# A change to a kernel

A Trainium2 kernel in raw Bass. Each change is traced through the code before it is run; then its result is given, and at the end why.

## The inputs

From the reference program:

~~~python
kernel_name = 'mk_adj_resnorm_d2_adj_r2_251bb5'
~~~

The reference program's inputs, by name, type and shape:

~~~text
x: float32 [64, 128, 256]
adj: float32 [64, 128, 128]
L0_gnn_W: float32 [256, 512]
L1_gnn_W1: float32 [512, 256]
L1_gnn_b1: float32 [512]
L1_gnn_gamma: float32 [512]
L1_gnn_beta: float32 [512]
L1_gnn_W2: float32 [256, 512]
L1_gnn_b2: float32 [256]
~~~

## The kernel

This version passes the check below. Lines that stand in the diff are not repeated here, as marked.

~~~python
import concourse.bass as bass
from concourse import mybir
from contextlib import ExitStack
def gnn_hypergraph_kernel(nc: bass.Bass, x: bass.AP, adj: bass.AP, gnn_w: bass.AP, w1: bass.AP,
                          b1: bass.AP, gamma: bass.AP, beta: bass.AP, w2: bass.AP, b2: bass.AP,
                          out: bass.AP):
    fp32 = mybir.dt.float32
    fp32r = mybir.dt.float32r
    bf16 = mybir.dt.bfloat16
    ALU = mybir.AluOpType
    ACT = mybir.ActivationFunctionType
    AX = mybir.AxisListType
    GRAPHS, P, D = x.shape
    HID = w1.shape[0]
    KD = D // P
    KH = HID // P
    PAIRS = GRAPHS // 2
    EPS_DEG = 1e-6
    EPS_LN = 1e-5
    TINY = 1.17549435e-38
    STAT = D + 2
    x_d = x.rearrange("(n g) p d -> n p g d", g=2)
    adj_d = adj.rearrange("(n g) p e -> n p g e", g=2)
    out_d = out.rearrange("(n g) p d -> n p g d", g=2)
    ctx = ExitStack()
    with ctx:
        def sb(name, shape, dt=fp32):
            return ctx.enter_context(nc.sbuf_tensor(name, shape, dt))
        def sem(name):
            return ctx.enter_context(nc.semaphore(name))
        ident = sb("ident", [P, P])
        ident_ones = sb("ident_ones", [P, P + 2], bf16)
        ones_col = sb("ones_col", [P, 2])
        hid_mean = sb("hid_mean", [P, P])
        minus_half = sb("minus_half", [P, 2])
        floors = sb("floors", [P, 4])
        w0_raw = sb("w0_raw", [P, D // P, 2 * D])
        w1_raw = sb("w1_raw", [P, KH, D])
        w2_raw = sb("w2_raw", [P, D // P, HID])
        wab = [sb(f"wab_{part}", [P, KD, 2 * D], fp32r) for part in ("high", "low")]
        w1t = [sb(f"w1t_{part}", [P, KD, HID], fp32r) for part in ("high", "low")]
        w2t = sb("w2t", [P, KH, D])
        w2g = sb("w2g", [P, KH, D + 2])
        w2c = [sb(f"w2c_{part}", [P, KH, D + 2], fp32r) for part in ("high", "low")]
        b1_col = sb("b1_col", [P, KH])
        gamma_col = sb("gamma_col", [P, KH])
        beta_col = sb("beta_col", [P, KH])
        beta_wide = sb("beta_wide", [P, KH, P])
        b2_rows = sb("b2_rows", [P, D])
        b2_half = sb("b2_half", [P, D])
        beta_w2 = sb("beta_w2", [P, D])
        x_sb = sb("x_sb", [P, 2, 2, D])
        adj_sb = sb("adj_sb", [P, 2, 2, P])
        hub_sb = sb("hub_sb", [P, 2, 2, P])
        sums = sb("sums", [P, 4])
        safe = sb("safe", [P, 4])
        recips = sb("recips", [P, 4])
        dn = sb("dn", [P, 2])
        picked = sb("picked", [P, 2, P])
# ... lines 60 to 73 stand in the diff
        veps1 = sb("veps1", [P, 2])
        rstd1 = sb("rstd1", [P, 2])
        x1 = sb("x1", [P, 2, D])
        x1_b2 = sb("x1_b2", [P, 2, 2, D])
        u_t = [sb(f"u_t_{part}", [P, KD, 2, P], fp32r) for part in ("high", "low")]
        h = sb("h", [P, KH, 2, P])
        h_split = [sb(f"h_{part}", [P, KH, 2, P], fp32r) for part in ("high", "low")]
        h_sq = sb("h_sq", [P, KH, 2, P])
        h_sq2 = sb("h_sq2", [P, KH // 2, 2, P])
        h_sq1 = sb("h_sq1", [P, 2, P])
        hsum = sb("hsum", [P, 2, 2])
        mean_sq = sb("mean_sq", [P, 2])
        var_h = sb("var_h", [P, 2])
# ... lines 87 to 92 stand in the diff
        veps2 = sb("veps2", [P, 2])
        rstd2 = sb("rstd2", [P, 2, 2])
        shift2 = sb("shift2", [P, 2, 2])
        out_sb = sb("out_sb", [P, 2, 2, D])
        bank = [ctx.enter_context(nc.psum_tensor(f"bank{i}", [P, 512], fp32)) for i in range(8)]
        ps_adj_t = bank[0][:, 0:2 * P]
        ps_edn_t = bank[0][:, 2 * P:4 * P]
        ps_edges_t = bank[1][:, 0:2 * (P + 2)].rearrange("p (g e) -> p g e", g=2)
        ps_g = bank[5][:, 0:2 * P]
# ... lines 102 to 109 stand in the diff
        s_consts = sem("consts")
        s_rows = sem("rows_ready")
        s_w_ps = [sem(f"w{i}_turned") for i in range(3)]
        s_w_hi = [sem(f"w{i}_high_ready") for i in range(3)]
        s_w_lo = [sem(f"w{i}_low_ready") for i in range(3)]
        s_w2t = sem("w2t_ready")
        s_w2g = sem("w2g_ready")
        s_beta_ps = sem("beta_in_psum")
        s_mean_ps = sem("mean_in_psum")
        s_beta_w2 = sem("beta_w2_ready")
        s_centred = sem("w2_centred")
        s_x_in = [sem(f"x_in{i}") for i in range(2)]
        s_adj_in = [sem(f"adj_in{i}") for i in range(2)]
        s_stored = [sem(f"stored{i}") for i in range(2)]
        s_sums = sem("sums_ready")
        s_safe = sem("safe_ready")
        s_recips = sem("recips_ready")
# ... lines 127 to 143 stand in the diff
        s_stats1 = sem("stats1_ready")
        s_mv1 = sem("mv1_ready")
        s_veps1 = sem("veps1_ready")
        s_rstd1 = sem("rstd1_ready")
        s_x1 = sem("x1_ready")
        s_x1_b2 = sem("x1_b2_ready")
        s_u_ps = sem("u_in_psum")
        s_u_hi = sem("u_t_high_ready")
        s_u_t = sem("u_t_ready")
        s_z_ps = sem("z_in_psum")
        s_h = sem("h_ready")
        s_h_hi = sem("h_high_ready")
        s_h_lo = sem("h_low_ready")
        s_h_sq = sem("h_sq_ready")
        s_h_sq2 = sem("h_sq2_ready")
        s_h_sq1 = sem("h_sq1_ready")
        s_q_ps = sem("q_in_psum")
        s_hsum = sem("hsum_ready")
        s_mean_sq = sem("mean_sq_ready")
        s_var_h = sem("var_h_ready")
# ... lines 164 to 169 stand in the diff
        s_mv2 = sem("mv2_ready")
        s_veps2 = sem("veps2_ready")
        s_rstd2 = sem("rstd2_ready")
        s_shift2 = sem("shift2_ready")
        s_out = sem("out_ready")
        HIGH, LOW = 0, 1
        PASSES = ((HIGH, HIGH), (HIGH, LOW), (LOW, HIGH))
        H_ORDER = [[(HIGH, 0), (HIGH, 1), (LOW, 0), (LOW, 1)], [(HIGH, 2), (HIGH, 3)], [(LOW, 2), (LOW, 3)]]
        def nth(i, c, per=1, k=0):
            return 2 * per * i + (per * c + k + 1)
        def loads(i, c):
            return 16 * i + 16 * (c // 2 + 1)
        def run(eng, step):
            for t in range(4):
                step(0, t)
            with eng.Fori(2, PAIRS // 2 - 2) as i:
                step(i, 0)
                step(i, 1)
            for t in range(PAIRS - 4, PAIRS + 3):
                step(0, t)
        def is_step(i, c, t):
# ... lines 191 to 196 stand in the diff
        @block.sync
        def _(sp):
# ... lines 199 to 205 stand in the diff
                    sp.dma_start(hub_sb[:, slot, g], row).then_inc(s_adj_in[slot], 16)
            def load_x(i, c):
                slot = c % 2
                if later(i, c, 2):
                    sp.wait_ge(s_pre1, nth(i, c - 2, 2, 1))
                sp.dma_start(x_sb[:, slot], x_d[2 * i + c]).then_inc(s_x_in[slot], 16)
            load_x(0, 0)
            sp.dma_start(w0_raw[:, :, :], gnn_w.rearrange("(b p) f -> p b f", p=P)).then_inc(s_w_in[0], 16)
            load_adj(0, 0)
            sp.dma_start(w1_raw[:, :, :], w1.rearrange("(b p) f -> p b f", p=P)).then_inc(s_w_in[1], 16)
            load_x(0, 1)
            load_adj(0, 1)
            with nc.allow_non_contiguous_dma(reason="three vectors of 512, once"):
                for col, vec in ((b1_col, b1), (gamma_col, gamma), (beta_col, beta)):
                    sp.dma_start(col[:, :], vec.rearrange("(k p) -> p k", p=P)).then_inc(s_vectors_in, 16)
            sp.dma_start(b2_rows[:, :], b2.rearrange("(a d) -> a d", a=1).to_broadcast([P, D])).then_inc(s_vectors_in, 16)
            sp.dma_start(w2_raw[:, :, :], w2.rearrange("(b p) f -> p b f", p=P)).then_inc(s_w_in[2], 16)
            load_adj(0, 2)
            def step(i, c):
                if live(i, c + 3):
                    load_adj(i, c + 3)
                if live(i, c - 3):
                    sp.wait_ge(s_out, nth(i, c - 3, 2, 1))
                    sp.dma_start(out_d[2 * i + (c - 3)], out_sb[:, (c - 3) % 2]).then_inc(s_stored[(c - 3) % 2], 16)
                if live(i, c + 2):
                    load_x(i, c + 2)
            run(sp, step)
            for slot in range(2):
                sp.wait_ge(s_stored[slot], 16 * (PAIRS // 2))
        @block.gpsimd
        def _(pool):
            nc.gpsimd.memset(ident[:, :], 0.0).then_inc(s_consts, 1)
            nc.gpsimd.memset(ident_ones[:, 0:P], 0.0).then_inc(s_consts, 1)
            nc.gpsimd.memset(ones_col[:, :], 1.0).then_inc(s_consts, 1)
            nc.gpsimd.memset(ident_ones[:, P:P + 2], 1.0).then_inc(s_consts, 1)
            nc.gpsimd.memset(hid_mean[:, :], 1.0 / HID).then_inc(s_consts, 1)
            nc.gpsimd.memset(minus_half[:, :], -0.5).then_inc(s_consts, 1)
            nc.gpsimd.memset(floors[:, 0:2], EPS_DEG).then_inc(s_consts, 1)
            nc.gpsimd.memset(floors[:, 2:4], TINY).then_inc(s_consts, 1)
            nc.gpsimd.memset(w2g[:, :, D:D + 2], 1.0).then_inc(s_consts, 1)
            pool.wait_ge(s_consts, 9)
            for m in (ident, ident_ones):
                nc.gpsimd.affine_select(out=m[:, 0:P], in_=m[:, 0:P], compare_op=ALU.not_equal, fill=1.0,
                                        base=0, pattern=[[-1, P]], channel_multiplier=1).then_inc(s_consts, 1)
            pool.wait_ge(s_consts, 11)
            pool.wait_ge(s_rows, 1)
# ... lines 252 to 269 stand in the diff
                    pool.wait_ge(s_x1, nth(i, c, 2, 1))
                    if later(i, c, 2):
                        pool.wait_ge(s_pre2, nth(i, c - 2, 2, 1))
                    for g in range(2):
                        nc.gpsimd.tensor_tensor(x1_b2[:, c % 2, g], x1[:, g], b2_half[:, :], ALU.add)\
                            .then_inc(s_x1_b2, 1)
            run(pool, step)
        @block.scalar
# ... lines 278 to 285 stand in the diff
                    nc.scalar.activation(w2t[:, 2 * j:2 * j + 2], bank[6 + j][:, :], ACT.Copy).then_inc(s_w2t, 1)
                act.wait_ge(s_w2t, 2)
                for k in range(KH):
                    nc.scalar.activation(w2g[:, k, 0:D], w2t[:, k, :], ACT.Copy, scale=gamma_col[:, k:k + 1])\
                        .then_inc(s_w2g, 1)
            def copy_x_t(i, c):
                act.wait_ge(s_x_ps, nth(i, c))
                nc.scalar.activation(x_t[HIGH][:, :], ps_x_t[:, :], ACT.Copy).then_inc(s_x_hi, 1)
            def high_parts(n, parts, banks):
                for k in range(KD):
                    act.wait_ge(s_w_ps[n], k + 1)
                    nc.scalar.activation(parts[HIGH][:, k], banks[k][:, :], ACT.Copy).then_inc(s_w_hi[n], 1)
            def step(i, c):
# ... lines 299 to 330 stand in the diff
                        act.wait_ge(s_stored[(c - 3) % 2], loads(i, c - 5))
                    for g in range(2):
# ... lines 333 to 341 stand in the diff
        @block.vector
        def _(dve):
            def low_part(parts, full, s_high, s_low, value):
                dve.wait_ge(s_high, value)
                nc.vector.tensor_tensor(parts[LOW][:, :], full, parts[HIGH][:, :].bitcast(fp32), ALU.subtract)\
                    .then_inc(s_low, 1)
            def low_parts(n, parts, banks):
                for k in range(KD):
                    dve.wait_ge(s_w_hi[n], k + 1)
                    nc.vector.tensor_tensor(parts[LOW][:, k], banks[k][:, :], parts[HIGH][:, k].bitcast(fp32),
                                            ALU.subtract).then_inc(s_w_lo[n], 1)
            def centre_w2():
                dve.wait_ge(s_beta_ps, 1)
                nc.vector.tensor_copy(beta_w2[:, :], bank[7][:, 0:D]).then_inc(s_beta_w2, 1)
                dve.wait_ge(s_mean_ps, 1)
                nc.vector.tensor_tensor(w2g[:, :, 0:D], w2g[:, :, 0:D],
                                        bank[6][:, 0:D].unsqueeze(1).to_broadcast([P, KH, D]), ALU.subtract)\
                    .then_inc(s_centred, 1)
                dve.wait_ge(s_centred, 1)
                dve.wait_ge(s_consts, 11)
                nc.vector.tensor_copy(w2c[HIGH][:, :], w2g[:, :]).then_inc(s_w_hi[2], 1)
                low_part(w2c, w2g[:, :], s_w_hi[2], s_w_lo[2], 1)
            def prepare(i, c):
                slot = c % 2
                a = adj_sb[:, slot]
                dve.wait_ge(s_adj_in[slot], 3 * loads(i, c))
                nc.vector.tensor_reduce(sums[:, 0:2], a, AX.X, ALU.add).then_inc(s_sums, 1)
                for g in range(2):
                    nc.vector.scalar_tensor_tensor(
                        out=picked[:, g], in0=adj_sb[:, slot, g], scalar=0.0, in1=hub_sb[:, slot, g],
                        op0=ALU.not_equal, op1=ALU.mult, accum_out=sums[:, 2 + g:3 + g]).then_inc(s_sums, 1)
                if later(i, c, 1):
                    dve.wait_ge(s_adj_ps, nth(i, c - 1))
                nc.vector.tensor_scalar(edges[:, :], a, 0.0, None, ALU.not_equal).then_inc(s_prep, 1)
# ... lines 376 to 387 stand in the diff
            def invert_counts(i, c):
                dve.wait_ge(s_adj_ps, nth(i, c))
# ... lines 390 to 400 stand in the diff
                    nc.vector.bn_stats(stats[:, g], pre[:, g]).then_inc(s_stats, 1)
                dve.wait_ge(s_stats, nth(i, c, 2, 1))
            def merge(i, c, stats, mv, veps, s_mv, s_veps):
                for g in range(2):
                    nc.vector.bn_aggr(mv[:, g], stats[:, g]).then_inc(s_mv, 1)
                dve.wait_ge(s_mv, nth(i, c, 2, 1))
                nc.vector.tensor_scalar(veps[:, :], mv[:, :, 1], EPS_LN, None, ALU.add).then_inc(s_veps, 1)
            def low_h(i, c, b):
                dve.wait_ge(s_h_hi, nth(i, c, 2, b))
# ... lines 410 to 424 stand in the diff
                    low_parts(1, w1t, ps_z)
                if live(i, c + 1):
                    prepare(i, c + 1)
                if live(i, c - 3):
                    dve.wait_ge(s_rstd2, nth(i, c - 3))
                    nc.vector.scalar_tensor_tensor(out=shift2[:, (c - 3) % 2], in0=mv2[:, :, 0], scalar=-1.0,
                                                   in1=rstd2[:, (c - 3) % 2],
                                                   op0=ALU.mult, op1=ALU.mult).then_inc(s_shift2, 1)
                if live(i, c):
                    dve.wait_ge(s_x_in[c % 2], loads(i, c))
                    for g in range(2):
                        dve.wait_ge(s_p_ps, nth(i, c, 2, g))
# ... lines 437 to 459 stand in the diff
                        dve.wait_ge(s_x1_b2, nth(i, c - 1, 2, 1))
# ... lines 461 to 472 stand in the diff
                        nc.vector.tensor_copy(hsum[:, g], ps_q[g][:, D:D + 3:2]).then_inc(s_hsum, 1)
# ... lines 474 to 482 stand in the diff
                    dve.wait_ge(s_var_h, nth(i, c - 1))
                    nc.vector.tensor_scalar(veps_h[:, :], var_h[:, :], 0.0, EPS_LN, ALU.max, ALU.add).then_inc(s_veps_h, 1)
                if is_step(i, c, 0):
                    centre_w2()
            dve.wait_ge(s_consts, 11)
            prepare(0, 0)
# ... lines 489 to 495 stand in the diff
                .then_inc(s_rows, 1)
            run(dve, step)
        @block.tensor
        def _(pe):
            mm = nc.tensor.matmul
            pe.wait_ge(s_consts, 11)
            def turn_weights(n, jobs):
                pe.wait_ge(s_w_in[n], 16)
                for dst, blocks in jobs:
                    for b, src in enumerate(blocks):
                        last = nc.tensor.transpose(dst[:, b * P:(b + 1) * P], src, ident[:, :])
                    last.then_inc(s_w_ps[n], 1)
            def turn_w0():
                turn_weights(0, [(ps_y[k], [w0_raw[:, b, f * D + k * P:f * D + (k + 1) * P]
                                            for f in range(2) for b in range(D // P)]) for k in range(KD)])
            def turn_w1():
                turn_weights(1, [(ps_z[k], [w1_raw[:, b, k * P:(k + 1) * P] for b in range(KH)]) for k in range(KD)])
            def turn_w2():
                pe.wait_ge(s_w_lo[1], KD)
                turn_weights(2, [(bank[6 + j], [w2_raw[:, b, k * P:(k + 1) * P] for k in (2 * j, 2 * j + 1)
                                            for b in range(D // P)]) for j in range(2)])
            def reduce_w2():
                pe.wait_ge(s_rows, 2)
                pe.wait_ge(s_w2g, KH)
                for k in range(KH):
                    last = mm(bank[7][:, 0:D], beta_wide[:, k, :], w2t[:, k, :], start=(k == 0), stop=(k == KH - 1))
                last.then_inc(s_beta_ps, 1)
                for k in range(KH):
                    last = mm(bank[6][:, 0:D], hid_mean[:, :], w2g[:, k, 0:D], start=(k == 0), stop=(k == KH - 1))
                last.then_inc(s_mean_ps, 1)
            def turn_x(i, c):
                slot = c % 2
                pe.wait_ge(s_x_in[slot], loads(i, c))
                if later(i, c, 1):
                    pe.wait_ge(s_x_t, nth(i, c - 1))
                if later(i, c, 3):
                    pe.wait_ge(s_pre2, nth(i, c - 3, 2, 1))
                for g in range(2):
                    for k in range(KD):
                        last = nc.tensor.transpose(ps_x_t[:, (g * KD + k) * P:(g * KD + k + 1) * P],
# ... lines 536 to 557 stand in the diff
                    pe.wait_ge(s_x_t, nth(i, c))
# ... lines 559 to 570 stand in the diff
                    for g in range(2):
# ... lines 572 to 603 stand in the diff
                if live(i, c - 1):
                    if is_step(i, c, 1):
                        pe.wait_ge(s_w_lo[2], 1)
                    for order in H_ORDER:
                        for g in range(2):
                            if g == 1 and order is H_ORDER[0]:
                                pe.wait_ge(s_h, nth(i, c - 1, KH, KH - 1))
                            for part, m in order:
                                if g == 0 and m % 2 == 0:
                                    pe.wait_ge((s_h_hi, s_h_lo)[part], nth(i, c - 1, 2, m // 2))
                                for other in ((HIGH, LOW) if part == HIGH else (HIGH,)):
                                    mm(ps_q[g][:, 0:D + 2], h_split[part][:, m, g, :], w2c[other][:, m, :],
                                       start=((part, m, other) == (HIGH, 0, HIGH)), stop=((part, m) == H_ORDER[-1][-1]))
                if live(i, c):
                    pe.wait_ge(s_g, nth(i, c))
                    for g in range(2):
                        pe.wait_ge(s_x1, nth(i, c, 2, g))
                        for k in range(KD):
                            last = mm(ps_u_t[:, (k * 2 + g) * P:(k * 2 + g + 1) * P], x1[:, g, k * P:(k + 1) * P],
                                      g_sb[:, c % 2, g, :], start=True, stop=True)
                    last.then_inc(s_u_ps, 1)
                if live(i, c - 1):
                    pe.wait_ge(s_h_sq1, nth(i, c - 1))
                    for g in range(2):
                        last = mm(ps_q[g][:, STAT:STAT + 1], h_sq1[:, g, :], ones_col[:, 0:1], start=True, stop=True)
                    last.then_inc(s_q_ps, 1)
            turn_w0()
            turn_x(0, 0)
            turn_adj(0, 0)
            turn_w1()
            pe.wait_ge(s_w_lo[0], KD)
            run(pe, step)
_INS = ['x', 'adj', 'L0_gnn_W', 'L1_gnn_W1', 'L1_gnn_b1', 'L1_gnn_gamma', 'L1_gnn_beta', 'L1_gnn_W2', 'L1_gnn_b2']
_OUTS = [((64, 128, 256), 'float32')]
def kernel(**inputs):
    import numpy as _np
    import concourse.bacc as _bacc
    from concourse import mybir as _mybir
    from concourse.bass_utils import run_bass_kernel_spmd as _run
    nc = _bacc.Bacc("TRN2", target_bir_lowering=False, num_devices=1)
    arrays, args = {}, []
    for name in _INS:
        a = _np.ascontiguousarray(inputs[name])
        arrays[f"in_{name}_dram"] = a
        args.append(nc.dram_tensor(f"in_{name}_dram", a.shape, _mybir.dt.from_np(a.dtype), kind="ExternalInput").ap())
    for i, (shape, dtype) in enumerate(_OUTS):
        dt = _mybir.dt.from_np(_np.dtype(dtype))
        args.append(nc.dram_tensor(f"out_{i}_dram", shape, dt, kind="ExternalOutput").ap())
    gnn_hypergraph_kernel(nc, *args)
    r = _run(nc, [arrays], core_ids=[0])
    got = tuple(r.results[0][f"out_{i}_dram"] for i in range(len(_OUTS)))
    return got[0]
~~~

## The check

Each version is built for the chip and then run in the instruction-level simulator with its race detector on. The run must end, and the outputs must be finite and agree with the reference within bounds. A version can fail by a data race, a semaphore race, a deadlock, NaN or inf, wrong values, a read of memory that it has not written, or a refusal by the build. The simulator fills memory that was never written with NaN and refuses most reads of bytes that still belong to an earlier tile.

## Change 1, to the kernel above

~~~diff
--- before.py
+++ after.py
@@ -60,14 +60,16 @@
         edges = sb("edges", [P, 2, P], bf16)
         adj_n = sb("adj_n", [P, 2, P])
         edges_dn = sb("edges_dn", [P, 2, P])
-        adj_t = sb("adj_t", [P, 2, 2, P])
+        adj_t = sb("adj_t", [P, 2, P])
+        adj_t_split = [sb(f"adj_t_{part}", [P, 2, 2, P], fp32r) for part in ("high", "low")]
         edges_dn_t = sb("edges_dn_t", [P, 2, P])
         counts = sb("counts", [P, 2])
         be = sb("be", [P, 2])
         edges_be_t = sb("edges_be_t", [P, 2, P])
         g_sb = sb("g_sb", [P, 2, 2, P])
+        g_split = [sb(f"g_{part}", [P, 2, 2, P], fp32r) for part in ("high", "low")]
         x_t = [sb(f"x_t_{part}", [P, 2, KD, P], fp32r) for part in ("high", "low")]
-        yb_sb = sb("yb_sb", [P, 2, D])
+        yb = [sb(f"yb_{part}", [P, 2, D], fp32r) for part in ("high", "low")]
         pre1 = sb("pre1", [P, 2, D])
         stats1 = sb("stats1", [P, 2, 6])
         mv1 = sb("mv1", [P, 2, 2])
@@ -87,6 +89,7 @@
         veps_h = sb("veps_h", [P, 2])
         rstd_h = sb("rstd_h", [P, 2])
         q_sb = sb("q_sb", [P, 2, D])
+        q_split = [sb(f"q_{part}", [P, 2, D], fp32r) for part in ("high", "low")]
         pre2 = sb("pre2", [P, 2, 2, D])
         stats2 = sb("stats2", [P, 2, 6])
         mv2 = sb("mv2", [P, 2, 2])
@@ -102,8 +105,9 @@
         ps_x_t = bank[2]
         ps_y = [bank[3], bank[4]]
         ps_u_t = bank[5]
-        ps_f = bank[2]
+        ps_f = [bank[3][:, D:2 * D], bank[4][:, D:2 * D]]
         ps_z = [bank[6], bank[7]]
+        ps_z_last = [bank[0], bank[2]]
         ps_q = [bank[6], bank[7]]
         s_w_in = [sem(f"w{i}_in") for i in range(3)]
         s_vectors_in = sem("vectors_in")
@@ -127,17 +131,23 @@
         s_dn = sem("dn_ready")
         s_prep = sem("prep_ready")
         s_adj_ps = sem("adj_transposed")
+        s_adj_n = sem("adj_n_ready")
         s_adj_t = sem("adj_t_ready")
+        s_adj_hi = sem("adj_t_high_ready")
+        s_adj_lo = sem("adj_t_low_ready")
         s_edn_t = sem("edges_dn_t_ready")
         s_counts = sem("counts_ready")
         s_be = sem("be_ready")
         s_ebe_t = sem("edges_be_t_ready")
         s_g_ps = sem("g_in_psum")
         s_g = sem("g_ready")
+        s_g_hi = sem("g_high_ready")
+        s_g_lo = sem("g_low_ready")
         s_x_ps = sem("x_transposed")
         s_x_hi = sem("x_t_high_ready")
         s_x_t = sem("x_t_ready")
         s_y_ps = sem("y_in_psum")
+        s_yb_hi = sem("yb_high_ready")
         s_yb = sem("yb_ready")
         s_p_ps = sem("p_in_psum")
         s_pre1 = sem("pre1_ready")
@@ -164,6 +174,8 @@
         s_veps_h = sem("veps_h_ready")
         s_rstd_h = sem("rstd_h_ready")
         s_q = sem("q_ready")
+        s_q_hi = sem("q_high_ready")
+        s_q_lo = sem("q_low_ready")
         s_f_ps = sem("f_in_psum")
         s_pre2 = sem("pre2_ready")
         s_stats2 = sem("stats2_ready")
@@ -191,6 +203,8 @@
             return isinstance(i, int) and c == t
         def live(i, c):
             return not isinstance(i, int) or 0 <= c < PAIRS
+        def z_banks(i, c):
+            return ps_z_last if is_step(i, c, PAIRS - 1) else ps_z
         def later(i, c, least):
             return not isinstance(i, int) or c >= least
         block = ctx.enter_context(nc.Block())
@@ -199,7 +213,8 @@
             def load_adj(i, c):
                 slot = c % 2
                 if later(i, c, 2):
-                    sp.wait_ge(s_prep, nth(i, c - 2, 3, 2))
+                    sp.wait_ge(s_prep, nth(i, c - 2, 2, 1))
+                    sp.wait_ge(s_adj_n, nth(i, c - 2, 2, 1))
                 sp.dma_start(adj_sb[:, slot], adj_d[2 * i + c]).then_inc(s_adj_in[slot], 16)
                 for g in range(2):
                     row = adj_d[2 * i + c, 0:1, g, :].to_broadcast([P, P])
@@ -252,18 +267,34 @@
             def inverse_root(i, c, rstd, veps, s_veps, s_rstd):
                 pool.wait_ge(s_veps, nth(i, c))
                 nc.gpsimd.tensor_tensor(rstd, veps[:, :], minus_half[:, :], ALU.pow).then_inc(s_rstd, 1)
+            def low_part(low, full, high, s_low):
+                nc.gpsimd.tensor_tensor(low, full, high.bitcast(fp32), ALU.subtract).then_inc(s_low, 1)
+            def sum_squares(i, c, b):
+                pool.wait_ge(s_h_sq, nth(i, c, 2, b))
+                nc.gpsimd.tensor_tensor(h_sq2[:, b], h_sq[:, 2 * b], h_sq[:, 2 * b + 1], ALU.add).then_inc(s_h_sq2, 1)
             def step(i, c):
+                if live(i, c):
+                    pool.wait_ge(s_adj_hi, nth(i, c))
+                    slot = c % 2
+                    low_part(adj_t_split[LOW][:, slot], adj_t[:, :], adj_t_split[HIGH][:, slot], s_adj_lo)
                 if live(i, c - 2):
                     inverse_root(i, c - 2, rstd_h[:, :], veps_h, s_veps_h, s_rstd_h)
+                    if later(i, c - 2, 1):
+                        pool.wait_ge(s_f_ps, nth(i, c - 3, 2, 1))
+                    for g in range(2):
+                        pool.wait_ge(s_q_hi, nth(i, c - 2, 2, g))
+                        low_part(q_split[LOW][:, g], q_sb[:, g], q_split[HIGH][:, g], s_q_lo)
                 if live(i, c - 3):
                     inverse_root(i, c - 3, rstd2[:, (c - 3) % 2], veps2, s_veps2, s_rstd2)
+                if live(i, c - 1):
+                    pool.wait_ge(s_g_hi, nth(i, c - 1))
+                    slot = (c - 1) % 2
+                    low_part(g_split[LOW][:, slot], g_sb[:, slot], g_split[HIGH][:, slot], s_g_lo)
+                    sum_squares(i, c - 1, 0)
                 if live(i, c):
                     inverse_root(i, c, rstd1[:, :], veps1, s_veps1, s_rstd1)
                 if live(i, c - 1):
-                    for b in range(2):
-                        pool.wait_ge(s_h_sq, nth(i, c - 1, 2, b))
-                        nc.gpsimd.tensor_tensor(h_sq2[:, b], h_sq[:, 2 * b], h_sq[:, 2 * b + 1], ALU.add)\
-                            .then_inc(s_h_sq2, 1)
+                    sum_squares(i, c - 1, 1)
                     pool.wait_ge(s_h_sq2, nth(i, c - 1, 2, 1))
                     nc.gpsimd.tensor_tensor(h_sq1[:, :], h_sq2[:, 0], h_sq2[:, 1], ALU.add).then_inc(s_h_sq1, 1)
                 if live(i, c):
@@ -278,8 +309,30 @@
         def _(act):
             def copy_adj_t(i, c):
                 act.wait_ge(s_adj_ps, nth(i, c))
-                nc.scalar.activation(adj_t[:, c % 2], ps_adj_t, ACT.Copy).then_inc(s_adj_t, 1)
+                if later(i, c, 1):
+                    act.wait_ge(s_adj_lo, nth(i, c - 1))
+                nc.scalar.activation(adj_t[:, :], ps_adj_t, ACT.Copy).then_inc(s_adj_t, 1)
+                nc.scalar.activation(adj_t_split[HIGH][:, c % 2], ps_adj_t, ACT.Copy).then_inc(s_adj_hi, 1)
                 nc.scalar.activation(edges_dn_t[:, :], ps_edn_t, ACT.Copy).then_inc(s_edn_t, 1)
+            def scale_adj(i, c):
+                act.wait_ge(s_recips, nth(i, c))
+                for g in range(2):
+                    nc.scalar.activation(adj_n[:, g], adj_sb[:, c % 2, g], ACT.Copy, scale=recips[:, g:g + 1])\
+                        .then_inc(s_adj_n, 1)
+            def scale_edges(i, c):
+                act.wait_ge(s_be, nth(i, c))
+                for g in range(2):
+                    nc.scalar.activation(edges_be_t[:, g], ps_edges_t[:, g, 0:P], ACT.Copy, scale=be[:, g:g + 1])\
+                        .then_inc(s_ebe_t, 1)
+            def relu_h(i, c, b):
+                act.wait_ge(s_z_ps, nth(i, c, KH, 2 * b + 1))
+                for m in (2 * b, 2 * b + 1):
+                    nc.scalar.activation(h[:, m], z_banks(i, c)[b][:, (m % 2) * 2 * P:(m % 2 + 1) * 2 * P],
+                                         ACT.Relu, bias=b1_col[:, m:m + 1]).then_inc(s_h, 1)
+                act.wait_ge(s_h, nth(i, c, KH, 2 * b + 1))
+                part = slice(2 * b, 2 * b + 2)
+                nc.scalar.activation(h_split[HIGH][:, part], h[:, part], ACT.Copy).then_inc(s_h_hi, 1)
+                nc.scalar.activation(h_sq[:, part], h[:, part], ACT.Square).then_inc(s_h_sq, 1)
             def scale_w2():
                 for j in range(2):
                     act.wait_ge(s_w_ps[2], j + 1)
@@ -299,32 +352,34 @@
                 if live(i, c - 1):
                     act.wait_ge(s_u_ps, nth(i, c - 1))
                     nc.scalar.activation(u_t[HIGH][:, :], ps_u_t[:, :], ACT.Copy).then_inc(s_u_hi, 1)
+                    if later(i, c - 1, 2):
+                        act.wait_ge(s_f_ps, nth(i, c - 3, 2, 1))
+                    slot = (c - 1) % 2
+                    nc.scalar.activation(g_split[HIGH][:, slot], g_sb[:, slot], ACT.Copy).then_inc(s_g_hi, 1)
                 if live(i, c):
                     for g in range(2):
                         act.wait_ge(s_y_ps, nth(i, c, 2, g))
-                        nc.scalar.activation(yb_sb[:, g], ps_y[g][:, D:2 * D], ACT.Copy).then_inc(s_yb, 1)
+                        nc.scalar.activation(yb[HIGH][:, g], ps_y[g][:, D:2 * D], ACT.Copy).then_inc(s_yb_hi, 1)
                 if is_step(i, c, 0):
                     scale_w2()
+                if live(i, c - 2):
+                    if later(i, c - 2, 1):
+                        act.wait_ge(s_f_ps, nth(i, c - 3, 2, 1))
+                    for g in range(2):
+                        act.wait_ge(s_q, nth(i, c - 2, 2, g))
+                        nc.scalar.activation(q_split[HIGH][:, g], q_sb[:, g], ACT.Copy).then_inc(s_q_hi, 1)
                 if live(i, c):
                     act.wait_ge(s_g_ps, nth(i, c))
-                    if later(i, c, 2):
-                        act.wait_ge(s_f_ps, nth(i, c - 2))
                     nc.scalar.activation(g_sb[:, c % 2], ps_g, ACT.Copy).then_inc(s_g, 1)
-                if live(i, c - 1):
-                    for m in range(KH):
-                        act.wait_ge(s_z_ps, nth(i, c - 1, KH, m | 1))
-                        nc.scalar.activation(h[:, m], ps_z[m // 2][:, (m % 2) * 2 * P:(m % 2 + 1) * 2 * P],
-                                             ACT.Relu, bias=b1_col[:, m:m + 1]).then_inc(s_h, 1)
-                        if m % 2:
-                            act.wait_ge(s_h, nth(i, c - 1, KH, m))
-                            nc.scalar.activation(h_split[HIGH][:, m - 1:m + 1], h[:, m - 1:m + 1], ACT.Copy)\
-                                .then_inc(s_h_hi, 1)
-                    for b in range(2):
-                        nc.scalar.activation(h_sq[:, 2 * b:2 * b + 2], h[:, 2 * b:2 * b + 2], ACT.Square)\
-                            .then_inc(s_h_sq, 1)
                 if live(i, c + 1):
                     copy_x_t(i, c + 1)
+                    scale_adj(i, c + 1)
+                if live(i, c - 1):
+                    relu_h(i, c - 1, 0)
+                    relu_h(i, c - 1, 1)
+                if live(i, c + 1):
                     copy_adj_t(i, c + 1)
+                    scale_edges(i, c + 1)
                 if live(i, c - 3):
                     act.wait_ge(s_shift2, nth(i, c - 3))
                     if later(i, c - 3, 2):
@@ -333,9 +388,11 @@
                         nc.scalar.activation(out_sb[:, (c - 3) % 2, g], pre2[:, (c - 3) % 2, g], ACT.Identity,
                                              bias=shift2[:, (c - 3) % 2, g:g + 1],
                                              scale=rstd2[:, (c - 3) % 2, g:g + 1]).then_inc(s_out, 1)
+            scale_adj(0, 0)
             high_parts(0, wab, ps_y)
             copy_x_t(0, 0)
             copy_adj_t(0, 0)
+            scale_edges(0, 0)
             high_parts(1, w1t, ps_z)
             act.wait_ge(s_vectors_in, 16 * 4)
             run(act, step)
@@ -376,12 +433,12 @@
                 dve.wait_ge(s_sums, nth(i, c, 3, 2))
                 nc.vector.tensor_tensor(safe[:, :], sums[:, :], floors[:, :], ALU.max).then_inc(s_safe, 1)
                 dve.wait_ge(s_safe, nth(i, c))
+                if later(i, c, 1):
+                    dve.wait_ge(s_adj_n, nth(i, c - 1, 2, 1))
                 nc.vector.reciprocal(recips[:, :], safe[:, :]).then_inc(s_recips, 1)
                 dve.wait_ge(s_recips, nth(i, c))
                 nc.vector.scalar_tensor_tensor(out=dn[:, :], in0=sums[:, 2:4], scalar=0.0, in1=recips[:, 2:4],
                                                op0=ALU.is_gt, op1=ALU.mult).then_inc(s_dn, 1)
-                nc.vector.tensor_tensor(adj_n[:, :], a, recips[:, 0:2].unsqueeze(2).to_broadcast([P, 2, P]),
-                                        ALU.mult).then_inc(s_prep, 1)
                 dve.wait_ge(s_dn, nth(i, c))
                 nc.vector.tensor_tensor(edges_dn[:, :], edges[:, :], dn[:, :].unsqueeze(2).to_broadcast([P, 2, P]),
                                         ALU.mult).then_inc(s_prep, 1)
@@ -390,11 +447,6 @@
                 nc.vector.tensor_scalar(counts[:, :], ps_edges_t[:, :, P], 1.0, None, ALU.max).then_inc(s_counts, 1)
                 dve.wait_ge(s_counts, nth(i, c))
                 nc.vector.reciprocal(be[:, :], counts[:, :]).then_inc(s_be, 1)
-            def scale_edges(i, c):
-                dve.wait_ge(s_be, nth(i, c))
-                nc.vector.tensor_tensor(edges_be_t[:, :], ps_edges_t[:, :, 0:P],
-                                        be[:, :].unsqueeze(2).to_broadcast([P, 2, P]), ALU.mult)\
-                    .then_inc(s_ebe_t, 1)
             def gather(i, c, pre, stats, s_pre, s_stats):
                 for g in range(2):
                     dve.wait_ge(s_pre, nth(i, c, 2, g))
@@ -410,15 +462,27 @@
                 part = slice(2 * b, 2 * b + 2)
                 nc.vector.tensor_tensor(h_split[LOW][:, part], h[:, part], h_split[HIGH][:, part].bitcast(fp32),
                                         ALU.subtract).then_inc(s_h_lo, 1)
+            def low_yb(i, c, g):
+                dve.wait_ge(s_yb_hi, nth(i, c, 2, g))
+                nc.vector.tensor_tensor(yb[LOW][:, g], ps_y[g][:, D:2 * D], yb[HIGH][:, g].bitcast(fp32),
+                                        ALU.subtract).then_inc(s_yb, 1)
+            def low_u(i, c):
+                low_part(u_t, ps_u_t[:, :], s_u_hi, s_u_t, nth(i, c))
             def step(i, c):
-                if live(i, c - 1):
-                    low_part(u_t, ps_u_t[:, :], s_u_hi, s_u_t, nth(i, c - 1))
+                if live(i, c - 1) and not is_step(i, c, PAIRS):
+                    low_u(i, c - 1)
+                if live(i, c):
+                    low_yb(i, c, 0)
                 if live(i, c - 2):
                     dve.wait_ge(s_rstd_h, nth(i, c - 2))
+                    if later(i, c - 2, 1):
+                        dve.wait_ge(s_q_lo, nth(i, c - 3, 2, 1))
                     for g in range(2):
                         nc.vector.scalar_tensor_tensor(
                             out=q_sb[:, g], in0=ps_q[g][:, 0:D], scalar=rstd_h[:, g:g + 1], in1=beta_w2[:, :],
                             op0=ALU.mult, op1=ALU.add).then_inc(s_q, 1)
+                if live(i, c):
+                    low_yb(i, c, 1)
                 if live(i, c - 3):
                     merge(i, c - 3, stats2, mv2, veps2, s_mv2, s_veps2)
                 if is_step(i, c, 0):
@@ -437,23 +501,13 @@
                         nc.vector.scalar_tensor_tensor(
                             out=pre1[:, g], in0=ps_y[g][:, 0:D], scalar=0.0, in1=x_sb[:, c % 2, g],
                             op0=ALU.max, op1=ALU.add).then_inc(s_pre1, 1)
-                if live(i, c - 2):
-                    dve.wait_ge(s_x1_b2, nth(i, c - 2, 2, 1))
-                    dve.wait_ge(s_f_ps, nth(i, c - 2))
-                    if later(i, c - 2, 2):
-                        dve.wait_ge(s_out, nth(i, c - 4, 2, 1))
-                    for g in range(2):
-                        nc.vector.scalar_tensor_tensor(
-                            out=pre2[:, c % 2, g], in0=x1_b2[:, c % 2, g], scalar=2.0, in1=ps_f[:, g * D:(g + 1) * D],
-                            op0=ALU.mult, op1=ALU.add).then_inc(s_pre2, 1)
-                if live(i, c):
                     gather(i, c, pre1, stats1, s_pre1, s_stats1)
+                if live(i, c + 1):
+                    low_part(x_t, ps_x_t[:, :], s_x_hi, s_x_t, nth(i, c + 1))
+                if live(i, c):
+                    merge(i, c, stats1, mv1, veps1, s_mv1, s_veps1)
                 if live(i, c - 1):
                     low_h(i, c - 1, 0)
-                if live(i, c):
-                    merge(i, c, stats1, mv1, veps1, s_mv1, s_veps1)
-                if live(i, c - 1):
-                    low_h(i, c - 1, 1)
                 if live(i, c):
                     dve.wait_ge(s_rstd1, nth(i, c))
                     if later(i, c, 1):
@@ -461,12 +515,23 @@
                     for g in range(2):
                         nc.vector.tensor_scalar(x1[:, g], pre1[:, g], mv1[:, g, 0:1], rstd1[:, g:g + 1],
                                                 ALU.subtract, ALU.mult).then_inc(s_x1, 1)
+                if live(i, c - 2):
+                    dve.wait_ge(s_x1_b2, nth(i, c - 2, 2, 1))
+                    if later(i, c - 2, 2):
+                        dve.wait_ge(s_out, nth(i, c - 4, 2, 1))
+                    for g in range(2):
+                        dve.wait_ge(s_f_ps, nth(i, c - 2, 2, g))
+                        nc.vector.scalar_tensor_tensor(
+                            out=pre2[:, c % 2, g], in0=x1_b2[:, c % 2, g], scalar=2.0, in1=ps_f[g],
+                            op0=ALU.mult, op1=ALU.add).then_inc(s_pre2, 1)
+                if live(i, c - 1):
+                    low_h(i, c - 1, 1)
                 if live(i, c + 1):
-                    low_part(x_t, ps_x_t[:, :], s_x_hi, s_x_t, nth(i, c + 1))
+                    invert_counts(i, c + 1)
                 if live(i, c - 2):
                     gather(i, c - 2, pre2[:, c % 2], stats2, s_pre2, s_stats2)
-                if live(i, c + 1):
-                    invert_counts(i, c + 1)
+                if is_step(i, c, PAIRS - 1):
+                    low_u(i, c)
                 if live(i, c - 1):
                     dve.wait_ge(s_q_ps, nth(i, c - 1))
                     for g in range(2):
@@ -474,9 +539,6 @@
                     dve.wait_ge(s_hsum, nth(i, c - 1, 2, 1))
                     nc.vector.scalar_tensor_tensor(out=mean_sq[:, :], in0=hsum[:, :, 0], scalar=1.0 / HID ** 2,
                                                    in1=hsum[:, :, 0], op0=ALU.mult, op1=ALU.mult).then_inc(s_mean_sq, 1)
-                if live(i, c + 1):
-                    scale_edges(i, c + 1)
-                if live(i, c - 1):
                     dve.wait_ge(s_mean_sq, nth(i, c - 1))
                     nc.vector.scalar_tensor_tensor(out=var_h[:, :], in0=hsum[:, :, 1], scalar=1.0 / HID,
                                                    in1=mean_sq[:, :], op0=ALU.mult, op1=ALU.subtract).then_inc(s_var_h, 1)
@@ -489,7 +551,6 @@
             low_parts(0, wab, ps_y)
             low_part(x_t, ps_x_t[:, :], s_x_hi, s_x_t, 1)
             invert_counts(0, 0)
-            scale_edges(0, 0)
             dve.wait_ge(s_vectors_in, 16 * 4)
             nc.vector.tensor_scalar(b2_half[:, :], b2_rows[:, :], 0.5, None, ALU.mult).then_inc(s_rows, 1)
             nc.vector.tensor_copy(beta_wide[:, :, :], beta_col[:, :].unsqueeze(2).to_broadcast([P, KH, P]))\
@@ -536,22 +597,22 @@
                                                    x_sb[:, slot, g, k * P:(k + 1) * P], ident[:, :])
                 last.then_inc(s_x_ps, 1)
             def turn_adj(i, c):
-                pe.wait_ge(s_prep, nth(i, c, 3, 2))
+                pe.wait_ge(s_prep, nth(i, c, 2, 1))
+                pe.wait_ge(s_adj_n, nth(i, c, 2, 1))
                 if later(i, c, 1):
-                    pe.wait_ge(s_adj_t, nth(i, c - 1))
                     pe.wait_ge(s_edn_t, nth(i, c - 1))
-                    pe.wait_ge(s_ebe_t, nth(i, c - 1))
+                    pe.wait_ge(s_ebe_t, nth(i, c - 1, 2, 1))
                 for g in range(2):
                     nc.tensor.transpose(ps_adj_t[:, g * P:(g + 1) * P], adj_n[:, g], ident[:, :])
                     nc.tensor.transpose(ps_edn_t[:, g * P:(g + 1) * P], edges_dn[:, g], ident[:, :])
                 for g in range(2):
                     last = mm(ps_edges_t[:, g, 0:P + 2], edges[:, g], ident_ones[:, :], start=True, stop=True)
                 last.then_inc(s_adj_ps, 1)
-            def product(dst, blocks, left, right):
+            def product(dst, blocks, left, right, added=False):
                 for n, (a, b) in enumerate(PASSES):
                     for k in range(blocks):
-                        last = mm(dst, left(a, k), right(b, k), start=(n == 0 and k == 0),
-                                  stop=(n == len(PASSES) - 1 and k == blocks - 1))
+                        last = mm(dst, left(a, k), right(b, k), start=(n == 0 and k == 0 and not added),
+                                  stop=(n == len(PASSES) - 1 and k == blocks - 1), skip_group_check=added)
                 return last
             def step(i, c):
                 if live(i, c):
@@ -559,12 +620,14 @@
                     for g in range(2):
                         if later(i, c, 1):
                             pe.wait_ge(s_pre1, nth(i, c - 1, 2, g))
+                        if later(i, c, 3):
+                            pe.wait_ge(s_pre2, nth(i, c - 3, 2, g))
                         last = product(ps_y[g][:, :], KD, lambda a, k: x_t[a][:, g, k, :], lambda b, k: wab[b][:, k, :])
                         last.then_inc(s_y_ps, 1)
                 if is_step(i, c, 0):
                     turn_w2()
                 if live(i, c):
-                    pe.wait_ge(s_ebe_t, nth(i, c))
+                    pe.wait_ge(s_ebe_t, nth(i, c, 2, 1))
                     pe.wait_ge(s_edn_t, nth(i, c))
                     if later(i, c, 1):
                         pe.wait_ge(s_u_t, nth(i, c - 1))
@@ -572,32 +635,35 @@
                         last = mm(ps_g[:, g * P:(g + 1) * P], edges_be_t[:, g, :], edges_dn_t[:, g, :],
                                   start=True, stop=True)
                     last.then_inc(s_g_ps, 1)
-                if live(i, c - 2):
-                    for g in range(2):
-                        pe.wait_ge(s_q, nth(i, c - 2, 2, g))
-                        last = mm(ps_f[:, g * D:(g + 1) * D], g_sb[:, c % 2, g, :], q_sb[:, g, :],
-                                  start=True, stop=True)
-                    last.then_inc(s_f_ps, 1)
-                if live(i, c):
-                    pe.wait_ge(s_adj_t, nth(i, c))
+                if live(i, c + 1):
+                    turn_x(i, c + 1)
+                if live(i, c):
+                    pe.wait_ge(s_adj_lo, nth(i, c))
                     for g in range(2):
                         pe.wait_ge(s_yb, nth(i, c, 2, g))
-                        mm(ps_y[g][:, 0:D], adj_t[:, c % 2, g, :], yb_sb[:, g, :], start=False, stop=True,
-                           skip_group_check=True)\
-                            .then_inc(s_p_ps, 1)
+                        product(ps_y[g][:, 0:D], 1, lambda a, k: adj_t_split[a][:, c % 2, g, :],
+                                lambda b, k: yb[b][:, g, :], added=True).then_inc(s_p_ps, 1)
                 if live(i, c - 1):
                     if is_step(i, c, 1):
                         pe.wait_ge(s_beta_w2, 1)
                         pe.wait_ge(s_centred, 1)
                     pe.wait_ge(s_u_t, nth(i, c - 1))
-                    if later(i, c - 1, 1):
+                    if later(i, c - 1, 1) and z_banks(i, c - 1) is ps_z:
                         pe.wait_ge(s_q, nth(i, c - 2, 2, 1))
                     for m in range(KH):
-                        last = product(ps_z[m // 2][:, (m % 2) * 2 * P:(m % 2 + 1) * 2 * P], KD,
+                        last = product(z_banks(i, c - 1)[m // 2][:, (m % 2) * 2 * P:(m % 2 + 1) * 2 * P], KD,
                                        lambda a, k: w1t[a][:, k, m * P:(m + 1) * P], lambda b, k: u_t[b][:, k])
                         last.then_inc(s_z_ps, 1)
+                if live(i, c - 2):
+                    for g in range(2):
+                        pe.wait_ge(s_q_lo, nth(i, c - 2, 2, g))
+                        if live(i, c):
+                            pe.wait_ge(s_pre1, nth(i, c, 2, g))
+                        elif live(i, c - 3):
+                            pe.wait_ge(s_pre2, nth(i, c - 3, 2, g))
+                        product(ps_f[g], 1, lambda a, k: g_split[a][:, c % 2, g, :], lambda b, k: q_split[b][:, g, :])\
+                            .then_inc(s_f_ps, 1)
                 if live(i, c + 1):
-                    turn_x(i, c + 1)
                     turn_adj(i, c + 1)
                 if is_step(i, c, 0):
                     reduce_w2()
~~~

### Trace

1. Hunks in order.
- Buffers: `adj_t` loses its two slots. `adj_t_split`, `g_split`, `yb`, `q_split` arrive as fp32r high/low pairs.
- PSUM: `ps_f` moves from bank 2 to columns D:2D of banks 3 and 4. `ps_z_last` is banks 0 and 2.
- Semaphores: `s_adj_n`, `s_adj_hi`, `s_adj_lo`, `s_g_hi`, `s_g_lo`, `s_yb_hi`, `s_q_hi`, `s_q_lo`. `s_prep` goes to 2 per pair, `s_f_ps` and `s_ebe_t` to 2.
- sync: `load_adj` waits on `s_prep` and `s_adj_n`.
- gpsimd: low parts of adj_t, q, g; `sum_squares` split in halves.
- scalar: `scale_adj`, `scale_edges`, `relu_h`, high copies of g, yb, q.
- vector: `adj_n` and `scale_edges` leave; `low_yb` and `low_u` arrive; pre2, low_h, merge and x_t move.
- tensor: `turn_adj` waits change, `product` gains `added`, `turn_x` moves up, f moves below z and is split by g.

2. Counts. `nth(i, c, per, k)` is `2*per*i + per*c + k + 1`. `s_prep` is raised by `edges` and `edges_dn`, two per pair, so `nth(i, c, 2, 1)` is the last of each. `s_adj_n` is raised once per g, two per pair, and waited as `nth(i, c, 2, 1)`. `s_f_ps` is raised once per g; its waits use `nth(i, c - 3, 2, 1)` and `nth(i, c - 2, 2, g)`. `s_ebe_t` likewise. All counts agree.

3. `adj_n` on the scalar engine. `scale_adj(c+1)` writes while the transposes of pair c may still read? ACT passed `act.wait_ge(s_adj_ps, nth(i, c))` inside `copy_adj_t(c)` one step earlier, and transposes complete before that increment, since MATMULs complete in program order. `recips` is rewritten only after `dve.wait_ge(s_adj_n, nth(i, c - 1, 2, 1))`. `adj_sb` is reloaded only after the `s_adj_n` wait in `load_adj`. Closed.

4. `s_adj_t` has no waiter left. The pool reads `adj_t` after `s_adj_hi`, which is raised by the ACT instruction issued after the `adj_t` write. Is the earlier write covered? The Trainium skill's PSUM page calls the ScalarE queue strict FIFO and says engine-attached increments fire on completion; it does not spell out that completion follows in order. The suspicion stays small and does not settle the outcome. The next `adj_t` write waits `s_adj_lo(c-1)`, which closes the reuse.

5. Start-up. ACT `scale_adj(0, 0)` waits `s_recips >= 1`, raised by DVE `prepare(0, 0)`, which at pair 0 needs only the DMA and the constants. PE `turn_adj(0, 0)` needs `s_prep >= 2` and `s_adj_n >= 2`. ACT then does high parts, `copy_x_t`, `copy_adj_t`, and `scale_edges(0, 0)` on `s_be >= 1`. DVE reaches `invert_counts(0, 0)` after `low_parts(0, ...)` and the x_t low part, both fed by ACT work that precedes `scale_edges`. No cycle here.

6. The y accumulation. `product(..., added=True)` never starts, so it adds to columns 0:D, whose bits the earlier `product(ps_y[g][:, :], ...)` set. `yb` high and low are read out before it, through `s_yb`. f starts a group in the same bank and clears its bits, yet it follows `pe.wait_ge(s_pre1, nth(i, c, 2, g))`, so nothing in 0:D still accumulates. Closed.

7. PE step order is now: Y(c), G(c), `turn_x(i, c + 1)`, P(c), z(c-1), f(c-2), `turn_adj(i, c + 1)`, q(c-1), U(c). The body of `turn_x` lies outside every hunk's altered lines and is printed in the kernel:
`if later(i, c, 3): pe.wait_ge(s_pre2, nth(i, c - 3, 2, 1))`.
Called with c+1, it waits for pre2 of pair c-2. That wait belonged to `ps_f = bank[2]`. Does the new place of the call still let it be met?

8. By hand.
- Step 0: `turn_x(0, 1)`; `later(0, 1, 3)` is false, no wait.
- Step 1: `turn_x(0, 2)`; `later(0, 2, 3)` is false.
- Step 2: `turn_x(0, 3)`; `later(0, 3, 3)` is true, so PE waits `s_pre2 >= nth(0, 0, 2, 1) = 2`.

Who raises `s_pre2`? Only the DVE block `if live(i, c - 2)`, which first does anything at step 2, for pair 0. Before each write it does `dve.wait_ge(s_f_ps, nth(i, c - 2, 2, g))`, that is `s_f_ps >= 1`, then `>= 2`.

Who raises `s_f_ps`? Only the PE block `product(ps_f[g], ...).then_inc(s_f_ps, 1)` under `if live(i, c - 2)`. It first runs at step 2 for pair 0, and in PE program order it stands below `turn_x(i, c + 1)`, P(2) and z(1).

9. Could the wait have been met earlier? At steps 0 and 1 `live(0, -2)` and `live(0, -1)` are false, so neither f nor pre2 has run; both semaphores are 0. PE stands at `s_pre2 >= 2`. Its own later f(0) is what DVE needs, and PE's queue does not pass a waiting instruction: the tensor page allows only LDWEIGHTS to be pulled ahead, with matmuls in program order. Before the change f(c-2) stood above `turn_x`, so the same wait was satisfiable; the move inverted the order.

10. DVE at step 2 stops even before f: pre1(2) waits `s_p_ps`, and P(2) also sits behind `turn_x(0, 3)` on PE. Either way DVE never reaches pre2(0). No other engine writes these semaphores. The cycle is PE `turn_x(3)` → DVE pre2(0) → PE f(0) → behind `turn_x(3)`.

11. Is anything met before step 2 of PE? Bank 3/4 reads by ACT (`yb[HIGH]`) and by DVE `low_yb` are chained through `s_yb_hi` for the same g, and P follows `s_yb`. z(0) in banks 6 and 7 at step 1 waits `s_centred`, and `centre_w2` in DVE step 0 follows `reduce_w2` in PE step 0. The `h` halves go through `s_h`, `s_h_hi` and `s_h_sq`. At step 1 `g_split[HIGH]` is copied from `g_sb` after ACT passed `s_u_ps`, which follows PE's `s_g` wait. No race found.

12. Operands: the gpsimd additions touch SBUF only; ACT reads one PSUM source; `low_yb` has one PSUM input and one SBUF input. The growth is about 13 KiB per partition, far from the limit for buffers of a few KiB each.

13. Remaining places. `ps_z_last` at step 32 writes banks 0 and 2 after PE passed `s_edn_t(31)`, `s_adj_lo(31)` and `s_x_t(31)`. q(31) into banks 6 and 7 follows `s_q_lo(30)`. `low_u(31)` at the end of DVE step 31 waits on ACT's first copy of step 32, which needs only U(31). These close, but they lie beyond step 2.

14. Weighing. The cycle in steps 8 to 10 is fixed by program order and hits on every schedule at step 2. The small doubt of step 4 is only possible. The forecast is that the version hangs with the tensor queue stopped at `turn_x(0, 3)` on `s_pre2 >= 2`.

Verdict before the run: it deadlocks (chance of passing: 3 in 100).

### Result

The version deadlocked.

~~~text
DeadlockException: Deadlock detected!
simulate(): machine quiescent with 32 timeline(s) still parked — deadlock:
  core 0 I-1182: parked on SemWait { wait: SyncWait { sync_type: semaphore, id: 151, ant_name: Some("p_in_psum"), wait_mode: sem_ge_imm, wait_value: Some(5), wait_reg: None }, receive_overhead_ns: 7 }
  core 0 I-2115: parked on SemWait { wait: SyncWait { sync_type: semaphore, id: 179, ant_name: Some("pre2_ready"), wait_mode: sem_ge_imm, wait_value: Some(2), wait_reg: None }, receive_overhead_ns: 29 }
  core 0 I-261: parked on SemWait { wait: SyncWait { sync_type: semaphore, id: 166, ant_name: Some("h_sq_ready"), wait_mode: sem_ge_imm, wait_value: Some(3), wait_reg: None }, receive_overhead_ns: 35 }
[cut]
~~~

## Trying a fix

Steps 8 to 10 found this: `pre2_ready` at 2 is the tensor wait in `turn_x(0, 3)`; `p_in_psum` at 5 is the vector wait for pair 2. That wait guarded bank 2 when `ps_f` lay there, so it must go. `Y(c)` guards the new banks.

~~~diff
--- before.py
+++ after.py
@@ -590,6 +590,4 @@
                 if later(i, c, 1):
                     pe.wait_ge(s_x_t, nth(i, c - 1))
-                if later(i, c, 3):
-                    pe.wait_ge(s_pre2, nth(i, c - 3, 2, 1))
                 for g in range(2):
                     for k in range(KD):
~~~

Bank 2 now holds only the transposed x until the last z, and `s_x_t` of the previous pair orders its readers before `turn_x`. The step 2 queue can reach P(2), z(1) and f(0), which release the vector engine. Banks 3 and 4 keep their own `s_pre2` waits before Y. The risk is a second fault hidden beyond step 2, in the drain with `ps_z_last` or in left-out lines; a walk through the printed waits shows none. Chance of passing: 87 in 100.

The patched version passed the check.

The pass confirms that the stale wait closed the cycle and that no other fault fails the check, the drain included. It is a cure, not a silencing. The patch adds no order, and gives up neither an overlap nor any part of the change. The printed code shows no other wait left over from the old place of `ps_f`. The patched version was not run on a chip.

## Why change 1 failed

A wait in an in-order queue can be met only if its producer needs nothing below it there. Before the change, P(c) and f(c-2) stood above `turn_x`, so its `s_pre2` wait could be met, and it guarded bank 2 while `ps_f = bank[2]`. A chip would hang as well: the cycle follows from program order, and the tensor page lets only LDWEIGHTS be pulled ahead (not run).

The trace in hindsight. The forecast of a hang was right. Step 8 decided it, with step 9 for the inverted order and step 10 for the second blocked wait; these steps hold. The 13 KiB of step 12 recounts to 13312 bytes.

Step 4's open doubt, the pool reading `adj_t` on `s_adj_hi` alone, is also in the patched version. The simulator accepted it there, which does not settle the chip. Step 13's places lay beyond this deadlock; the patched version ran through them. The deadlock finding did not rest on left-out lines.

To carry over. When a block is moved up an in-order queue, check every wait inside it, including those in an unchanged helper, for a producer that depends on work now below it. When a buffer moves to another PSUM bank, check whether the old bank's waits still guard anything.
